# A change to a kernel

A Trainium2 kernel in raw Bass. Each change is traced through the code before it is run; then its result is given, and at the end why.

## The inputs

From the reference program:

~~~python
kernel_name = 'mk_conv_preact_d1_conv_nchw384_946706'
_drawn_inputs = setup_inputs
def setup_inputs(seed: int = 0):
    np.random.seed(seed)
    _w = jnp.asarray
    def _rec_inputs():
        import jax
        import jax.numpy as jnp
        _gk = jax.random.key(seed)
        x = -4.65e-05 + 0.9999 * jax.random.normal(jax.random.fold_in(_gk, 1), (32, 384, 64, 64), jnp.float32)
        return x
    x = _rec_inputs()
    def _L0_conv_setup():
        import jax, jax.numpy as jnp
        from jax import lax
        import numpy as np
        H, W = (64, 64)
        K = 5
        SIGMA = 0.5
        CHAN_PER_POS = 8
        INIT_STRIDE = 16
        BATCH = 32
        def _num_offsets(h, w, s):
            ny = (h - s) // s * 2 + 1
            nx = (w - s) // s * 2 + 1
            return (ny, nx, ny * nx - 1)
        def _displace(x, off_int):
            _, _, _, h, w = x.shape
            def shift_one(xp, dxy):
                dx, dy = (dxy[0], dxy[1])
                ys = jnp.arange(h) - dy
                xs = jnp.arange(w) - dx
                ym = (ys >= 0) & (ys < h)
                xm = (xs >= 0) & (xs < w)
                ysc = jnp.clip(ys, 0, h - 1)
                xsc = jnp.clip(xs, 0, w - 1)
                out = xp[:, :, ysc][:, :, :, xsc]
                return out * (ym[:, None] & xm[None, :]).astype(xp.dtype)
            return jax.vmap(shift_one, in_axes=(1, 0), out_axes=1)(x, off_int)
        key = jax.random.key(seed)
        k1, k2 = jax.random.split(key)
        ny, nx, npos = _num_offsets(H, W, INIT_STRIDE)
        C = npos * CHAN_PER_POS
        x = jax.random.normal(k1, (BATCH, C, H, W), dtype=jnp.float32)
        offs = []
        for ih in range(-(ny // 2), ny // 2 + 1):
            for iw in range(-(nx // 2), nx // 2 + 1):
                if ih == 0 and iw == 0:
                    continue
                offs.append([iw * INIT_STRIDE, ih * INIT_STRIDE])
        offset = jnp.asarray(np.array(offs, dtype=np.float32))
        offset = offset + jax.random.uniform(k2, offset.shape, dtype=jnp.float32, minval=-0.4, maxval=0.4)
        return {'x': x, 'offset': offset}
    _L0_conv_all = _L0_conv_setup()
    _L0_conv_in = {k: v for k, v in _L0_conv_all.items() if k in ('offset', )}
    del _L0_conv_all
    return {
        "x": x,
        "L0_conv_offset": _L0_conv_in["offset"],
    }
def setup_inputs(seed=0):
    import zlib
    import numpy as np
    out = dict(_drawn_inputs(seed))
    spreads = {}
    factors = {}
    for name, (base, spread) in spreads.items():
        noise = np.random.default_rng([zlib.crc32(name.encode()), seed]).standard_normal(out[name].shape)
        drawn = base * np.exp(spread * noise) if base else spread * noise
        out[name] = jnp.asarray(drawn.astype(out[name].dtype))
    for name, factor in factors.items():
        out[name] = (out[name] * factor).astype(out[name].dtype)
    return out
~~~

## The kernel

This version passes the check below. Lines that stand in the diff are not repeated here, as marked.

~~~python
import concourse.bass as bass
from concourse import mybir
from contextlib import ExitStack
F32 = mybir.dt.float32
I32 = mybir.dt.int32
ALU = mybir.AluOpType
ACT = mybir.ActivationFunctionType
AX = mybir.AxisListType
BATCH, CH, HW = 32, 384, 64
P = 128
POSITIONS = 48
B = 2
LANES = 4
R = 4
BLOCKS = HW // R
SUPER = 24
NSUPER = CH // SUPER
Q = SUPER // LANES
POS = 3
QP = Q // POS
GROUPS = 2
QG = Q // GROUPS
ROW = R * HW
STEP = Q * ROW
HALF = QG * ROW
CHUNK = 2 * ROW
CHUNKS = QG
# ... lines 28 to 35 stand in the diff
EPS = 1e-5
ROUND = 12582912.0
FAR = 200.0
OUT = 1024.0
def displaced_conv(nc: bass.Bass, x: bass.AP, offset: bass.AP, out: bass.AP):
    def tiled(a):
        return a.rearrange("(m b) (s q a) (h r) w -> m b s (a h) q (r w)", b=B, s=NSUPER, q=Q, a=LANES, r=R)
    x_t, out_t = tiled(x), tiled(out)
    off_row = offset.rearrange("(o p) k -> o (p k)", o=1)
    with ExitStack() as ctx:
        def sb(name, shape, dt=F32):
            return ctx.enter_context(nc.sbuf_tensor(name, shape, dt))
        def sem(name):
            return ctx.enter_context(nc.semaphore(name))
# ... lines 50 to 65 stand in the diff
        ax = sb("ax", [P, POS, HW])
        lane_i = sb("lane_i", [P, 1], I32)
        lane = sb("lane", [P, 1])
        half_lane = sb("half_lane", [P, 1])
        low_a = sb("low_a", [P, 1])
        low = sb("low", [P, 1])
        image = sb("image", [P, 1])
        same = sb("same", [P, B])
        back = sb("back", [P, 1])
        column_i = sb("column_i", [P, P // B, B], I32)
        column = sb("column", [P, P // B, B])
        grid_i = sb("grid_i", [P, KINDS, HW], I32)
        grid = sb("grid", [P, KINDS, HW])
        src_i = sb("src_i", [P, KINDS], I32)
        src = sb("src", [P, KINDS])
        off = sb("off", [P, POSITIONS, 2])
        offc = sb("offc", [P, POSITIONS, 2])
        rnd_a = sb("rnd_a", [P, POSITIONS, 2])
        rnd = sb("rnd", [P, POSITIONS, 2])
        sub = sb("sub", [P, POSITIONS, 2])
        tap = sb("tap", [P, TAPS, POSITIONS * 2])
        tap_sq = sb("tap_sq", [P, TAPS, POSITIONS * 2])
        tap_e = sb("tap_e", [P, TAPS, POSITIONS * 2])
        tap_sum = sb("tap_sum", [P, POSITIONS, 2])
        tap_inv = sb("tap_inv", [P, POSITIONS, 2])
        shift5 = sb("shift5", [P, POSITIONS, KINDS])
        sub5 = sb("sub5", [P, POSITIONS, KINDS])
        gain = sb("gain", [P, POSITIONS])
        place5 = sb("place5", [P, POSITIONS, KINDS])
        ok_lo = sb("ok_lo", [P, POSITIONS, KINDS])
        ok_hi = sb("ok_hi", [P, POSITIONS, KINDS])
        valid5 = sb("valid5", [P, POSITIONS, KINDS])
        far5 = sb("far5", [P, POSITIONS, KINDS])
        place = sb("place", [P, POSITIONS, KINDS])
        t_int = sb("t_int", [P, POS, KINDS, HW])
        t_full = sb("t_full", [P, POS, KINDS, HW])
        t_isq = sb("t_isq", [P, POS, KINDS, HW])
        t_fsq = sb("t_fsq", [P, POS, KINDS, HW])
        t_exp = sb("t_exp", [P, POS, KINDS, HW])
        t_msk = sb("t_msk", [P, POS, KINDS, HW])
        next_ax = sb("next_ax", [P, POS, HW])
        yp = ctx.enter_context(nc.psum_tensor("yp", [P, LANES, 512], F32))
        xp = ctx.enter_context(nc.psum_tensor("xp", [P, 4, 2, ROW], F32))
        loaded = [sem(f"loaded{i}") for i in range(SLOTS)]
# ... lines 110 to 117 stand in the diff
        norm0_ready = sem("norm0_ready")
        norm1_ready = sem("norm1_ready")
        norm1_free = sem("norm1_free")
        y_done = sem("y_done")
# ... lines 122 to 128 stand in the diff
        prep = sem("prep")
        taps_sq = sem("taps_sq")
        taps_exp = sem("taps_exp")
        dist_ready = sem("dist_ready")
        sq_ready = sem("sq_ready")
        exp_ready = sem("exp_ready")
# ... lines 135 to 146 stand in the diff
            def superblock(c, head=False, tail=False):
                for s in range(STEPS):
                    step(c, s, head, tail)
            superblock(0, head=True)
            with nc_engine[0].Fori(1, NSUPER - 1) as c:
                superblock(c)
            superblock(NSUPER - 1, tail=True)
        nc_engine = [None]
        @block.sync
        def _(sync):
            sync.dma_start(off[:, :, :], off_row.to_broadcast([P, 2 * POSITIONS])).then_inc(off_loaded, 16)
            def load(c, s):
                for b in range(B):
                    sync.dma_start(xin[b:P:B, s], x_t[s, b, c]).then_inc(loaded[s], 16)
            for s in range(SLOTS):
                load(0, s)
            with sync.Fori(1, NSUPER) as c:
                for s in range(SLOTS):
                    sync.wait_ge(stored[s], 16 * B * c)
                    load(c, s)
            for s in range(SLOTS):
                sync.wait_ge(stored[s], 16 * B * NSUPER)
        @block.gpsimd
        def _(pool):
            nc_engine[0] = pool
            for a in range(LANES):
                rows = slice(32 * a, 32 * a + 32)
                pool.iota(grid_i[rows, 0:R, :], pattern=[[1, R], [-1, R], [-R, BLOCKS]], base=0,
                          channel_multiplier=R // B).then_inc(consts, 1)
                pool.iota(src_i[rows, 0:R], pattern=[[1, R]], base=0, channel_multiplier=R // B).then_inc(consts, 1)
                pool.iota(lane_i[rows], pattern=[[0, 1]], base=0, channel_multiplier=1).then_inc(consts, 1)
            pool.wait_ge(consts, 3 * LANES)
            pool.iota(column_i[:], pattern=[[0, P // B], [1, B]], base=0, channel_multiplier=0).then_inc(consts, 1)
            pool.wait_ge(consts, 3 * LANES + 1)
            for q in range(QP):
                rows = slice(64 * q, 64 * q + 64)
                pool.iota(grid_i[rows, R:KINDS, :], pattern=[[0, 1], [-1, HW]], base=0,
                          channel_multiplier=1).then_inc(consts, 1)
                pool.iota(src_i[rows, R:KINDS], pattern=[[0, 1]], base=0, channel_multiplier=1).then_inc(consts, 1)
            pool.wait_ge(consts, IOTAS)
            pool.memset(mhalf[:, :], -0.5).then_inc(filled, 1)
            def whole_distances(c):
                if c is 0:
                    pool.wait_ge(shifts, 1)
                else:
                    pool.wait_ge(made, c)
                pool.tensor_tensor(t_int[:], grid[:, None, :, :].to_broadcast([P, POS, KINDS, HW]),
                                   place[:, bass.ds(POS * c, POS), :].unsqueeze(3).to_broadcast([P, POS, KINDS, HW]),
                                   ALU.add).then_inc(dist_ready, 1)
            def full_distances(c):
                pool.wait_ge(dist_ready, 2 * c + 1)
                pool.tensor_tensor(t_full[:], t_int[:],
                                   sub5[:, bass.ds(POS * c, POS), :].unsqueeze(3).to_broadcast([P, POS, KINDS, HW]),
                                   ALU.add).then_inc(dist_ready, 1)
# ... lines 201 to 239 stand in the diff
                                   rstd[:, cv, col:col + 1], bias[:, cv, col:col + 1],
# ... lines 241 to 265 stand in the diff
            run(step)
        @block.vector
        def _(dve):
            nc_engine[0] = dve
            n = [0]
            def own(ins):
                n[0] += 1
                ins.then_inc(prep, 1)
            def settle():
                dve.wait_ge(prep, n[0])
            def tsc(o, i, s1, s2, op0, op1):
                own(nc.vector.tensor_scalar(o, i, s1, s2, op0, op1))
            def shift_and_fraction():
                dve.wait_ge(consts, IOTAS)
                own(nc.vector.tensor_copy(lane[:], lane_i[:]))
                own(nc.vector.tensor_copy(column[:], column_i[:]))
                own(nc.vector.tensor_copy(grid[:], grid_i[:]))
                own(nc.vector.tensor_copy(src[:], src_i[:]))
                settle()
                tsc(half_lane[:], lane[:], 0.5, -0.25, ALU.mult, ALU.add)
                settle()
                tsc(low_a[:], half_lane[:], ROUND, 0.0, ALU.add, ALU.add)
                settle()
                tsc(low[:], low_a[:], -ROUND, 0.0, ALU.add, ALU.add)
                settle()
                own(nc.vector.scalar_tensor_tensor(out=image[:], in0=low[:], scalar=-2.0, in1=lane[:],
                                                   op0=ALU.mult, op1=ALU.add))
                settle()
                own(nc.vector.tensor_copy(same[:, 1:2], image[:]))
                tsc(same[:, 0:1], image[:], -1.0, 1.0, ALU.mult, ALU.add)
                tsc(back[:], image[:], -float(R // B), 0.0, ALU.mult, ALU.add)
                settle()
                nc.vector.tensor_scalar(ones[:].rearrange("p (n b) -> p n b", b=B), column[:], image[:, 0:1],
                                        1.0 / (CHUNKS * P // B), ALU.is_equal, ALU.mult).then_inc(filled, 1)
                tsc(grid[:, 0:R], grid[:, 0:R], back[:, 0:1], 0.0, ALU.add, ALU.add)
                tsc(src[:, 0:R], src[:, 0:R], back[:, 0:1], 0.0, ALU.add, ALU.add)
                dve.wait_ge(off_loaded, 16)
                tsc(offc[:], off[:], FAR, -FAR, ALU.min, ALU.max)
                settle()
                tsc(rnd_a[:], offc[:], ROUND, 0.0, ALU.add, ALU.add)
                settle()
                tsc(rnd[:], rnd_a[:], -ROUND, 0.0, ALU.add, ALU.add)
                settle()
                own(nc.vector.tensor_tensor(sub[:], offc[:], rnd[:], ALU.subtract))
                for kind in range(KINDS):
                    own(nc.vector.tensor_copy(shift5[:, :, kind], rnd[:, :, 1 if kind < R else 0]))
                settle()
                for kind in range(KINDS):
                    own(nc.vector.tensor_copy(sub5[:, :, kind], sub[:, :, 1 if kind < R else 0]))
                for k in range(TAPS):
                    tsc(tap[:, k, :], sub[:].rearrange("p n k -> p (n k)"), float(k - TAPS // 2), 0.0, ALU.add, ALU.add)
                own(nc.vector.tensor_tensor(place5[:], shift5[:],
                                            src[:, None, :].to_broadcast([P, POSITIONS, KINDS]), ALU.add))
                settle()
                nc.vector.engine_nop().then_inc(taps_sq, 1)
                tsc(ok_lo[:], place5[:], 0.0, 0.0, ALU.is_ge, ALU.add)
                tsc(ok_hi[:], place5[:], float(HW - 1), 0.0, ALU.is_le, ALU.add)
                settle()
                own(nc.vector.tensor_tensor(valid5[:], ok_lo[:], ok_hi[:], ALU.mult))
                settle()
                tsc(far5[:], valid5[:], -OUT, OUT, ALU.mult, ALU.add)
                settle()
# ... lines 328 to 337 stand in the diff
                own(nc.vector.tensor_tensor(gain[:], tap_inv[:, :, 0], tap_inv[:, :, 1], ALU.mult))
                settle()
            def values(c):
                dve.wait_ge(exp_ready, c + 1)
                if c is not 0:
                    dve.wait_ge(next_ax_ready, c)
                    dve.wait_ge(next_ay_ready, B * c)
                nc.vector.scalar_tensor_tensor(out=t_msk[:].rearrange("p a k w -> p (a k w)"),
                                               in0=t_isq[:].rearrange("p a k w -> p (a k w)"), scalar=4.0,
                                               in1=t_exp[:].rearrange("p a k w -> p (a k w)"),
                                               op0=ALU.is_le, op1=ALU.mult).then_inc(made, 1)
            def swap_rows(c):
                if c is not 0:
# ... lines 351 to 413 stand in the diff
                if not start:
                    add_x(t - 1, s_old, 0)
                if more:
                    statistics(c_far, far, 2)
                if not start:
# ... lines 419 to 428 stand in the diff
                add_x(TOTAL - 1, STEPS - 1, part)
        @block.scalar
        def _(act):
            nc_engine[0] = act
            act.wait_ge(taps_sq, 1)
            nc.scalar.activation(tap_sq[:], tap[:], ACT.Square).then_inc(taps_sq, 1)
            act.wait_ge(taps_sq, 2)
            nc.scalar.activation(tap_e[:], tap_sq[:], ACT.Exp, scale=-2.0).then_inc(taps_exp, 1)
            def square(c, part):
                source, target = ((t_int, t_isq), (t_full, t_fsq))[part]
                act.wait_ge(dist_ready, 2 * c + part + 1)
                nc.scalar.activation(target[:], source[:], ACT.Square).then_inc(sq_ready, 1)
            def exponential(c):
                act.wait_ge(sq_ready, 2 * c + 2)
                nc.scalar.activation(t_exp[:], t_fsq[:], ACT.Exp, scale=-2.0).then_inc(exp_ready, 1)
            def fill_rows(c, part):
# ... lines 445 to 459 stand in the diff
                                     ACT.Identity, bias=bias[:, cv, col:col + 1],
                                     scale=rstd[:, cv, col:col + 1]).then_inc(norm0_ready, 1)
            def copy_y(t, v, first):
                act.wait_ge(y_done, t + 1)
                if not first:
                    act.wait_ge(x_done, ADDS * (t - 1))
                nc.scalar.activation(y[:, v].rearrange("p k r a m -> p a (k r) m"),
                                     yp[:, :, 0:POS * P].rearrange("p a (n m) -> p a n m", m=32),
                                     ACT.Copy).then_inc(y_ready, 1)
            square(0, 0)
            square(0, 1)
            exponential(0)
            act.wait_ge(filled, FILLS)
            for part in range(B):
# ... lines 474 to 497 stand in the diff
            run(step)
            for s in range(STEPS - BEHIND, STEPS):
# ... lines 500 to 577 stand in the diff
    import concourse.bacc as _bacc
    from concourse import mybir as _mybir
    from concourse.bass_utils import run_bass_kernel_spmd as _run
    nc = _bacc.Bacc("TRN2", target_bir_lowering=False, num_devices=1)
    arrays, args = {}, []
    for name in _INS:
        a = _np.ascontiguousarray(inputs[name])
        arrays[f"in_{name}_dram"] = a
        args.append(nc.dram_tensor(f"in_{name}_dram", a.shape, _mybir.dt.from_np(a.dtype), kind="ExternalInput").ap())
    args.append(nc.dram_tensor("out_dram", (BATCH, CH, HW, HW), F32, kind="ExternalOutput").ap())
    displaced_conv(nc, *args)
    r = _run(nc, [arrays], core_ids=[0])
    return r.results[0]["out_dram"]
~~~

## The check

Each version is built for the chip and then run in the instruction-level simulator with its race detector on. The run must end, and the outputs must be finite and agree with the reference within bounds. A version can fail by a data race, a semaphore race, a deadlock, NaN or inf, wrong values, a read of memory that it has not written, or a refusal by the build. The simulator fills memory that was never written with NaN and refuses most reads of bytes that still belong to an earlier tile. The race detector takes semaphore waits and drains, with what follows from them, as order. Queue order serves between TensorE's matmuls and transposes, except in the row-tile case below; on another engine it does not order a compute instruction's write after an earlier compute instruction's read, whatever the distance. It also counts as data races, when nothing orders them, two engines on one PSUM bank and 32-partition quadrant, reads included; two matmuls from different row tiles of one tiling mode into one bank and quadrant; and two Pool instructions in which different Q7 cores both read or both write the same 16 partitions, the cores being counted from each operand's start partition. A wait on an engine's compute instruction covers its earlier compute instructions. Most reads of SBUF or PSUM bytes last written under another tensor's name are refused, padding included.

## Change 1, to the kernel above

~~~diff
--- before.py
+++ after.py
@@ -28,8 +28,10 @@
 STEPS = BATCH // B
 TOTAL = NSUPER * STEPS
 SLOTS = 16
-QUAD = 4
-AHEAD = 10
+PAIR = 2
+LEAD = 2
+AHEAD = PAIR * (LEAD + 1)
+RING = 4
 BEHIND = 2
 KINDS = R + 1
 TAPS = 5
@@ -50,16 +52,17 @@
         xin = sb("xin", [P, SLOTS, Q, ROW])
         norm = sb("norm", [P, 2, R, Q * HW])
         y = sb("y", [P, 2, POS, R, LANES, 32])
-        stats = sb("stats", [P, 4, 2, CHUNKS, 3 * GROUPS])
-        both = sb("both", [P, 2, QUAD * GROUPS, 3])
-        mean_sq = sb("mean_sq", [P, 2, QUAD * GROUPS])
-        minus_mean = sb("minus_mean", [P, 2, QUAD * GROUPS])
-        inner = sb("inner", [P, 2, QUAD * GROUPS])
-        spread = sb("spread", [P, 2, QUAD * GROUPS])
-        var = sb("var", [P, 2, QUAD * GROUPS])
-        rstd = sb("rstd", [P, 2, QUAD * GROUPS])
-        bias = sb("bias", [P, 2, QUAD * GROUPS])
-        mhalf = sb("mhalf", [P, QUAD * GROUPS])
+        stats = sb("stats", [P, RING, PAIR, CHUNKS, 3 * GROUPS])
+        summands = sb("summands", [P, PAIR, CHUNKS, 3 * GROUPS])
+        both = sb("both", [P, 2, PAIR * GROUPS, 3])
+        mean_sq = sb("mean_sq", [P, 2, PAIR * GROUPS])
+        minus_mean = sb("minus_mean", [P, 2, PAIR * GROUPS])
+        inner = sb("inner", [P, 2, PAIR * GROUPS])
+        spread = sb("spread", [P, 2, PAIR * GROUPS])
+        var = sb("var", [P, 2, PAIR * GROUPS])
+        rstd = sb("rstd", [P, 2, PAIR * GROUPS])
+        bias = sb("bias", [P, 2, PAIR * GROUPS])
+        mhalf = sb("mhalf", [P, PAIR * GROUPS])
         ones = sb("ones", [P, P])
         next_ay = sb("next_ay", [P, POS, R, P])
         ay = sb("ay", [P, POS, R, P])
@@ -110,8 +113,12 @@
         stored = [sem(f"stored{i}") for i in range(SLOTS)]
         off_loaded = sem("off_loaded")
         bn_done = sem("bn_done")
-        stats_ready = sem("stats_ready")
+        summands_free = sem("summands_free")
+        copied = sem("copied")
+        first_summands = sem("first_summands")
+        summands_ready = sem("summands_ready")
         stat_summed = sem("stat_summed")
+        first_sums = sem("first_sums")
         sums_ready = sem("sums_ready")
         small = sem("small")
         coef_ready = sem("coef_ready")
@@ -122,7 +129,8 @@
         y_ready = sem("y_ready")
         x_started = sem("x_started")
         x_done = sem("x_done")
-        result_ready = sem("result_ready")
+        result0_ready = sem("result0_ready")
+        result1_ready = sem("result1_ready")
         consts = sem("consts")
         filled = sem("filled")
         shifts = sem("shifts")
@@ -135,12 +143,13 @@
         made = sem("made")
         next_ax_ready = sem("next_ax_ready")
         next_ay_ready = sem("next_ay_ready")
-        mats_ready = sem("mats_ready")
+        mats_ready = [sem(f"mats{k}_ready") for k in range(POS)]
         ax_ready = sem("ax_ready")
         block = ctx.enter_context(nc.Block())
         SMALLS = 6
         ADDS = 2
-        MATS = POS
+        PAIRS = TOTAL // PAIR
+        SPARE = 2
         IOTAS = 2 * LANES + 1 + LANES + 2 * 2
         FILLS = 2
         def run(step):
@@ -201,39 +210,51 @@
             def column_matrices(c):
                 pool.wait_ge(made, c + 1)
                 if c is not 0:
-                    pool.wait_ge(ax_ready, c)
+                    pool.wait_ge(ax_ready, STEPS * c)
                 pool.tensor_tensor(next_ax[:], t_msk[:, :, R, :],
                                    gain[:, bass.ds(POS * c, POS)].unsqueeze(2).to_broadcast([P, POS, HW]),
                                    ALU.mult).then_inc(next_ax_ready, 1)
-            def square_means(pair, j):
-                pool.wait_ge(bn_done, 2 * CHUNKS * (pair + 1))
-                means = stats[:, j].rearrange("p t n s -> p (t n) s")
-                pool.tensor_tensor(means[:, :, 0:6:3], means[:, :, 1:6:3], means[:, :, 1:6:3],
-                                   ALU.mult).then_inc(stats_ready, 1)
-            def coefficients(quad, v, used=True):
+            def make_summands(pair, j, early=False):
+                pool.wait_ge(bn_done, PAIR * CHUNKS * (pair + 1))
+                if pair is not 0:
+                    pool.wait_ge(stat_summed, pair)
+                pool.sem_inc(summands_free, 1)
+                source = stats[:, j].rearrange("p t n (g f) -> p (t n g) f", f=3)
+                target = summands[:].rearrange("p t n (g f) -> p (t n g) f", f=3)
+                pool.tensor_scalar(target[:, :, 1:3], source[:, :, 1:3], 1.0, 0.0, ALU.mult, ALU.add).then_inc(copied, 1)
+                pool.wait_ge(copied, pair + 1)
+                ready = pool.tensor_tensor(target[:, :, 0:1], source[:, :, 1:2], source[:, :, 1:2], ALU.mult)
+                if early:
+                    ready.then_inc(first_summands, 1)
+                else:
+                    ready.then_inc(summands_ready, PAIR)
+            def coefficients(pair, v, early=False, used=True):
                 mean = both[:, v, :, 1]
-                pool.wait_ge(sums_ready, 2 * (quad + 1))
+                if early:
+                    pool.wait_ge(first_sums, pair + 1)
+                else:
+                    pool.wait_ge(sums_ready, PAIR * (pair - 1))
                 if used:
-                    pool.wait_ge(norm0_ready, QUAD * (quad - 1))
-                    pool.wait_ge(norm1_ready, QUAD * (quad - 1))
+                    pool.wait_ge(norm0_ready, PAIR * (pair - 1))
+                    pool.wait_ge(norm1_ready, PAIR * (pair - 1))
                 pool.tensor_tensor(mean_sq[:, v], mean, mean, ALU.mult).then_inc(small, 1)
                 pool.tensor_scalar(minus_mean[:, v], mean, -1.0, 0.0, ALU.mult, ALU.add).then_inc(small, 1)
                 pool.tensor_scalar(inner[:, v], both[:, v, :, 2], 2.0 / CHUNK, EPS, ALU.mult,
                                    ALU.add).then_inc(small, 1)
-                pool.wait_ge(small, SMALLS * quad + 3)
+                pool.wait_ge(small, SMALLS * pair + 3)
                 pool.tensor_tensor(spread[:, v], inner[:, v], both[:, v, :, 0], ALU.add).then_inc(small, 1)
-                pool.wait_ge(small, SMALLS * quad + 4)
+                pool.wait_ge(small, SMALLS * pair + 4)
                 pool.tensor_tensor(var[:, v], spread[:, v], mean_sq[:, v], ALU.subtract).then_inc(small, 1)
-                pool.wait_ge(small, SMALLS * quad + 5)
+                pool.wait_ge(small, SMALLS * pair + 5)
                 pool.tensor_tensor(rstd[:, v], var[:, v], mhalf[:, :], ALU.pow).then_inc(small, 1)
-                pool.wait_ge(small, SMALLS * quad + 6)
+                pool.wait_ge(small, SMALLS * pair + 6)
                 pool.tensor_tensor(bias[:, v], minus_mean[:, v], rstd[:, v], ALU.mult).then_inc(coef_ready, 1)
-            def normalise(t, s, quad, first=False):
-                pool.wait_ge(coef_ready, quad + 1)
+            def normalise(t, s, pair, first=False):
+                pool.wait_ge(coef_ready, pair + 1)
                 if not first:
                     pool.wait_ge(y_done, t - 1)
                 pool.sem_inc(norm1_free, 1)
-                cv, col = s // QUAD % 2, GROUPS * (s % QUAD) + 1
+                cv, col = s // PAIR % 2, GROUPS * (s % PAIR) + 1
                 cols = slice(QG * HW, 2 * QG * HW)
                 pool.tensor_scalar(norm[:, s % 2, :, cols].rearrange("p r (q w) -> p q r w", w=HW),
                                    xin[:, s, QG:].rearrange("p q (r w) -> p q r w", w=HW),
@@ -241,25 +262,26 @@
                                    ALU.mult, ALU.add).then_inc(norm1_ready, 1)
             whole_distances(0)
             full_distances(0)
-            square_means(0, 0)
-            square_means(1, 1)
-            coefficients(0, 0, used=False)
+            make_summands(0, 0, early=True)
+            coefficients(0, 0, early=True, used=False)
+            normalise(0, 0, 0, first=True)
             column_matrices(0)
-            normalise(0, 0, 0, first=True)
-            square_means(2, 2)
-            square_means(3, 3)
+            make_summands(1, 1, early=True)
             def step(c, s, head, tail):
-                t, quad = STEPS * c + s, QUAD * c + s // QUAD
+                t, p = STEPS * c + s, STEPS // PAIR * c + s // PAIR
                 if not (tail and s == STEPS - 1):
-                    normalise(t + 1, (s + 1) % STEPS, QUAD * c + (s + 1) // QUAD, first=head and s == 0)
-                if s % 2 == 0 and not (tail and s // 2 + 4 >= STEPS // 2):
-                    square_means(STEPS // 2 * c + s // 2 + 4, s // 2 % 4)
-                if s % QUAD == 1 and not (tail and s // QUAD + 1 >= STEPS // QUAD):
-                    coefficients(quad + 1, (s // QUAD + 1) % 2, used=not (head and s < QUAD))
+                    normalise(t + 1, (s + 1) % STEPS, STEPS // PAIR * c + (s + 1) // PAIR, first=head and s == 0)
+                if head and s == 0:
+                    coefficients(1, 1, early=True, used=False)
+                if not (tail and s // PAIR + LEAD >= STEPS // PAIR):
+                    if s % PAIR == 0:
+                        make_summands(p + LEAD, (s // PAIR + LEAD) % RING)
+                    else:
+                        coefficients(p + LEAD, (s // PAIR + LEAD) % 2)
                 if not tail:
                     if s == 2:
                         whole_distances(c + 1)
-                    if s == 3:
+                    if s == 4:
                         full_distances(c + 1)
                     if s == 10:
                         column_matrices(c + 1)
@@ -328,10 +350,11 @@
                 own(nc.vector.tensor_tensor(place[:], shift5[:], far5[:], ALU.add))
                 settle()
                 nc.vector.engine_nop().then_inc(shifts, 1)
-            def all_gains():
+            def gain_sums():
                 dve.wait_ge(taps_exp, 1)
                 own(nc.vector.tensor_reduce(tap_sum[:].rearrange("p n k -> p (n k)"),
                                             tap_e[:].rearrange("p t m -> p m t"), AX.X, ALU.add))
+            def all_gains():
                 settle()
                 own(nc.vector.reciprocal(tap_inv[:], tap_sum[:]))
                 settle()
@@ -351,63 +374,70 @@
                     dve.wait_ge(y_done, STEPS * c)
                 dve.wait_ge(next_ay_ready, B * (c + 1))
                 for k in range(POS):
-                    nc.vector.tensor_copy(ay[:, k], next_ay[:, k]).then_inc(mats_ready, 1)
+                    nc.vector.tensor_copy(ay[:, k], next_ay[:, k]).then_inc(mats_ready[k], STEPS)
             def swap_columns(c):
                 dve.wait_ge(next_ax_ready, c + 1)
                 if c is not 0:
                     dve.wait_ge(x_done, ADDS * STEPS * c)
-                nc.vector.tensor_copy(ax[:], next_ax[:]).then_inc(ax_ready, 1)
+                nc.vector.tensor_copy(ax[:], next_ax[:]).then_inc(ax_ready, STEPS)
             def statistics(c, s, n, pair=None):
                 if n == 0:
                     dve.wait_ge(loaded[s], 16 * B * (c + 1))
                 if pair is not None:
-                    dve.wait_ge(stat_summed, pair - 3)
-                nc.vector.bn_stats(stats[:, s // 2 % 4, s % 2, n, :],
+                    if isinstance(pair, int) and pair < RING + LEAD:
+                        dve.wait_ge(first_summands, pair - RING + 1)
+                    else:
+                        dve.wait_ge(summands_ready, PAIR * (pair - RING + 1 - LEAD))
+                nc.vector.bn_stats(stats[:, s // PAIR % RING, s % PAIR, n, :],
                                    xin[:, s].rearrange("p (g q) f -> p q f g", g=GROUPS)[:, n]).then_inc(bn_done, 1)
-            def sums(pair, j, read=None):
-                n = 2 * GROUPS
-                if read is not None:
-                    dve.wait_ge(coef_ready, read)
+            def sums(pair, v, early=False, read=False):
+                if read:
+                    dve.wait_ge(coef_ready, pair - 1)
                 dve.wait_ge(stat_summed, pair + 1)
-                nc.vector.tensor_reduce(both[:, j // 2, n * (j % 2):n * (j % 2 + 1)].rearrange("p (t g) f -> p t (g f)", t=2),
-                                        xp[:, 3, 1, 0:n * 9].rearrange("p (t n e) -> p t e n", t=2, n=CHUNKS),
-                                        AX.X, ALU.add).then_inc(sums_ready, 1)
+                ready = nc.vector.tensor_reduce(
+                    both[:, v].rearrange("p (t g) f -> p t (g f)", t=PAIR),
+                    xp[:, 3, 1, 0:PAIR * GROUPS * 9].rearrange("p (t n e) -> p t e n", t=PAIR, n=CHUNKS), AX.X, ALU.add)
+                if early:
+                    ready.then_inc(first_sums, 1)
+                else:
+                    ready.then_inc(sums_ready, PAIR)
             def add_x(t, s, part):
                 dve.wait_ge(x_done, ADDS * t + part + 1)
                 if part == 0:
                     at = xin[:, s, 4:6, :]
-                    nc.vector.tensor_tensor(at, xp[:, 2:4, 0], at, ALU.add).then_inc(result_ready, 1)
+                    nc.vector.tensor_tensor(at, xp[:, 2:4, 0], at, ALU.add).then_inc(result0_ready, 1)
                 else:
                     at = xin[:, s, 0:4, :].rearrange("p (k h) f -> p h k f", h=QP)
-                    nc.vector.tensor_tensor(at, xp[:, 0:2], at, ALU.add).then_inc(result_ready, 1)
-            shift_and_fraction()
-            for s in range(QUAD):
+                    nc.vector.tensor_tensor(at, xp[:, 0:2], at, ALU.add).then_inc(result1_ready, 1)
+            def all_statistics(s):
                 for part in range(CHUNKS):
                     statistics(0, s, part)
-            sums(0, 0)
-            sums(1, 1)
+            shift_and_fraction()
+            nc.vector.engine_nop().then_inc(result0_ready, SPARE)
+            nc.vector.engine_nop().then_inc(result1_ready, SPARE)
+            all_statistics(0)
+            all_statistics(1)
+            gain_sums()
+            sums(0, 0, early=True)
             all_gains()
             values(0)
+            all_statistics(2)
             swap_columns(0)
             swap_rows(0)
-            for s in range(QUAD, 2 * QUAD):
-                for part in range(CHUNKS):
-                    statistics(0, s, part)
-            for s in range(2 * QUAD, AHEAD):
-                for part in range(CHUNKS):
-                    statistics(0, s, part, pair=4 if part == 0 and s == 2 * QUAD else None)
-            sums(2, 2)
-            sums(3, 3)
-            nc.vector.engine_nop().then_inc(result_ready, ADDS)
+            all_statistics(3)
+            sums(1, 1, early=True)
+            all_statistics(4)
+            all_statistics(5)
             def step(c, s, head, tail):
-                t, quad = STEPS * c + s, QUAD * c + s // QUAD
+                t, p = STEPS * c + s, STEPS // PAIR * c + s // PAIR
                 start = head and s == 0
                 far = (s + AHEAD) % STEPS
                 c_far = c + (s + AHEAD) // STEPS
                 more = not (tail and s + AHEAD >= STEPS)
                 s_old = (s - 1) % SLOTS
+                ring_used = far % PAIR == 0 and not (head and s + AHEAD < PAIR * RING)
                 if more:
-                    statistics(c_far, far, 0, STEPS // 2 * c + (s + AHEAD) // 2 if far % 2 == 0 else None)
+                    statistics(c_far, far, 0, p + LEAD + 1 if ring_used else None)
                     statistics(c_far, far, 1)
                 if s == STEPS - 1 and not tail:
                     swap_rows(c + 1)
@@ -419,10 +449,9 @@
                     add_x(t - 1, s_old, 1)
                 if s == 0 and not head:
                     swap_columns(c)
-                if s % 2 == 0 and not (tail and s // 2 + 4 >= STEPS // 2):
-                    sums(STEPS // 2 * c + s // 2 + 4, s // 2 % 4,
-                         read=quad + 1 if s % QUAD == 0 else None)
-                if not tail and s == 8:
+                if s % PAIR == 0 and not (tail and s // PAIR + LEAD >= STEPS // PAIR):
+                    sums(p + LEAD, (s // PAIR + LEAD) % 2, read=True)
+                if not tail and s == 9:
                     values(c + 1)
             run(step)
             for part in range(ADDS):
@@ -445,15 +474,15 @@
                 if part == 0:
                     act.wait_ge(made, c + 1)
                     if c is not 0:
-                        act.wait_ge(mats_ready, MATS * c)
+                        act.wait_ge(mats_ready[POS - 1], STEPS * c)
                 nc.scalar.activation(next_ay[:].rearrange("p n r (m b) -> p n (r m) b", b=B)[:, :, :, part],
                                      t_msk[:, :, 0:R].rearrange("p n r m -> p n (r m)"), ACT.Identity,
                                      scale=same[:, part:part + 1]).then_inc(next_ay_ready, 1)
-            def normalise(t, s, quad, first):
-                act.wait_ge(coef_ready, quad + 1)
+            def normalise(t, s, pair, first):
+                act.wait_ge(coef_ready, pair + 1)
                 if not first:
                     act.wait_ge(y_done, t - 1)
-                cv, col = s // QUAD % 2, GROUPS * (s % QUAD)
+                cv, col = s // PAIR % 2, GROUPS * (s % PAIR)
                 cols = slice(0, QG * HW)
                 nc.scalar.activation(norm[:, s % 2, :, cols].rearrange("p r (q w) -> p q r w", w=HW),
                                      xin[:, s, 0:QG].rearrange("p q (r w) -> p q r w", w=HW),
@@ -474,24 +503,25 @@
                 fill_rows(0, part)
             normalise(0, 0, 0, True)
             def store(c, s, t):
-                act.wait_ge(result_ready, ADDS * (t + 2))
+                act.wait_ge(result0_ready, SPARE + t + 1)
+                act.wait_ge(result1_ready, SPARE + t + 1)
                 for b in range(B):
                     act.dma_start(out_t[s, b, c], xin[b:P:B, s]).then_inc(stored[s], 16)
             def step(c, s, head, tail):
                 t = STEPS * c + s
-                nxt = (s + 1) % STEPS
-                q_next = QUAD * c + (s + 1) // QUAD
                 if not (tail and s == STEPS - 1):
-                    normalise(t + 1, nxt, q_next, head and s == 0)
+                    normalise(t + 1, (s + 1) % STEPS, STEPS // PAIR * c + (s + 1) // PAIR, head and s == 0)
                 copy_y(t, s % 2, head and s <= 1)
                 if s >= BEHIND:
                     store(c, s - BEHIND, t - BEHIND)
                 elif not head:
                     store(c - 1, s - BEHIND + STEPS, t - BEHIND)
                 if not tail:
-                    if 4 <= s < 6:
-                        square(c + 1, s - 4)
+                    if s == 4:
+                        square(c + 1, 0)
                     if s == 6:
+                        square(c + 1, 1)
+                    if s == 7:
                         exponential(c + 1)
                     if 10 <= s < 10 + B:
                         fill_rows(c + 1, s - 10)
@@ -500,78 +530,86 @@
                 store(NSUPER - 1, s, TOTAL - STEPS + s)
         @block.tensor
         def _(pe):
-            def sum_stats(pair, j, t=None):
-                pe.wait_ge(stats_ready, pair + 1)
-                if t is not None:
-                    pe.wait_ge(result_ready, ADDS * t + 1)
-                if pair is not 0:
-                    pe.wait_ge(sums_ready, pair)
-                nc.tensor.matmul(xp[:, 3, 1, 0:2 * GROUPS * 9], ones[:, :],
-                                 stats[:, bass.ds(j, 1)].rearrange("p v t g s -> p (v t g s)"),
+            def sum_stats():
+                nc.tensor.matmul(xp[:, 3, 1, 0:PAIR * GROUPS * 9], ones[:, :],
+                                 summands[:].rearrange("p t n s -> p (t n s)"),
                                  start=True, stop=True).then_inc(stat_summed, 1)
-            def y_products(t, v, first=False, c=None):
-                if not first:
-                    pe.wait_ge(y_ready, t)
-                for k in range(POS):
-                    if k < GROUPS:
-                        pe.wait_ge((norm0_ready, norm1_ready)[k], t + 1)
-                    if c is not None:
-                        pe.wait_ge(mats_ready, MATS * c + k + 1)
-                    for r in range(R):
-                        for m in range(2):
-                            cols, outs = slice(P * k + 64 * m, P * k + 64 * m + 64), slice(64 * m, 64 * m + 64)
-                            for a in range(LANES):
-                                rows = slice(32 * a, 32 * a + 32)
-                                last = nc.tensor.matmul(yp[outs, a, P * k:P * (k + 1)], norm[rows, v, r, cols],
-                                                        ay[rows, k, r, :], start=(r == 0), stop=(r == R - 1))
-                last.then_inc(y_done, 1)
-            def x_products(t, v, pair=None, column_set=None):
-                pe.wait_ge(result_ready, ADDS * t + 1)
-                if pair is not None:
-                    pe.wait_ge(sums_ready, pair + 1)
-                if column_set is not None:
-                    pe.wait_ge(ax_ready, column_set)
-                pe.wait_ge(y_ready, t + 1)
+            def y_product(k, v):
+                for r in range(R):
+                    for a in range(LANES):
+                        rows = slice(32 * a, 32 * a + 32)
+                        last = nc.tensor.matmul(yp[:, a, P * k:P * (k + 1)], norm[rows, v, r, P * k:P * (k + 1)],
+                                                ay[rows, k, r, :], start=(r == 0), stop=(r == R - 1))
+                if k == POS - 1:
+                    last.then_inc(y_done, 1)
+            def x_product(k, v):
+                for r in range(R):
+                    for h, m in ((0, 0), (1, 0), (0, 1), (1, 1)):
+                        rows, outs = slice(64 * h, 64 * h + 64), slice(64 * m, 64 * m + 64)
+                        last = nc.tensor.matmul(xp[outs, 2 * (k // 2) + h, k % 2, HW * r:HW * (r + 1)],
+                                                y[rows, v, k, r].rearrange("p a m -> p (a m)")[:, outs], ax[rows, k],
+                                                start=True, stop=True)
+                if k > 0:
+                    last.then_inc(x_done, 1)
+            def x_products(v, results):
                 pe.sem_inc(x_started, 1)
-                for k in (2, 0, 1):
-                    if k == 0:
-                        pe.wait_ge(result_ready, ADDS * (t + 1))
-                        pe.sem_inc(x_started, 1)
-                    for r in range(R):
-                        for h, m in ((0, 0), (1, 0), (0, 1), (1, 1)):
-                            rows, outs = slice(64 * h, 64 * h + 64), slice(64 * m, 64 * m + 64)
-                            last = nc.tensor.matmul(xp[outs, 2 * (k // 2) + h, k % 2, HW * r:HW * (r + 1)],
-                                                    y[rows, v, k, r].rearrange("p a m -> p (a m)")[:, outs], ax[rows, k],
-                                                    start=True, stop=True)
-                    if k > 0:
-                        last.then_inc(x_done, 1)
-            def two_steps(c, i, j, first=False, more=True):
-                t = STEPS * c + 2 * i
-                pair = STEPS // 2 * c + i + 4 if more else None
-                y_products(t, 0, first, c)
-                if not first:
-                    x_products(t - 1, 1)
+                x_product(2, v)
+                pe.wait_ge(result1_ready, results)
+                pe.sem_inc(x_started, 1)
+                x_product(0, v)
+                x_product(1, v)
+            def begin_y(number, evicted):
+                if evicted is not None:
+                    pe.wait_ge(y_ready, evicted)
+                pe.wait_ge(norm0_ready, number)
+                pe.wait_ge(mats_ready[0], number)
+                y_product(0, 0)
+            def two_steps(one, head=False, more=True, last=False):
+                two, three = one + 1, one + 2
+                if not isinstance(one, int):
+                    two, three = pe.snap(two), pe.snap(three)
+                pe.wait_ge(norm1_ready, one)
+                pe.wait_ge(mats_ready[1], one)
+                y_product(1, 0)
+                pe.wait_ge(mats_ready[2], one)
+                y_product(2, 0)
+                if not head:
+                    pe.wait_ge(result0_ready, one)
+                    x_products(1, one)
+                    if more:
+                        pe.wait_ge(summands_ready, one)
+                        pe.wait_ge(result0_ready, two)
+                        sum_stats()
+                pe.wait_ge(y_ready, one)
+                pe.wait_ge(norm0_ready, two)
+                y_product(0, 1)
+                pe.wait_ge(norm1_ready, two)
+                y_product(1, 1)
+                y_product(2, 1)
+                if head:
+                    pe.wait_ge(first_summands, LEAD)
+                    sum_stats()
+                    pe.wait_ge(first_sums, LEAD)
+                    pe.wait_ge(summands_ready, one)
+                    sum_stats()
                 if more:
-                    sum_stats(pair, j, None if first else t)
-                y_products(t + 1, 1)
-                x_products(t, 0, pair, c + 1)
+                    pe.wait_ge(sums_ready, one)
+                pe.wait_ge(ax_ready, one)
+                pe.wait_ge(result0_ready, two)
+                x_products(0, two)
+                if not last:
+                    begin_y(three, two)
             pe.wait_ge(filled, FILLS)
-            for j in range(4):
-                sum_stats(j, j)
-            two_steps(0, 0, 0, first=True)
-            with pe.Fori(1, 4) as j:
-                two_steps(0, j, j)
-            with pe.Fori(0, 4) as j:
-                two_steps(0, j + 4, j)
-            with pe.Fori(1, NSUPER - 1) as c:
-                with pe.Fori(0, 2) as h:
-                    with pe.Fori(0, 4) as j:
-                        two_steps(c, 4 * h + j, j)
-            with pe.Fori(0, 4) as j:
-                two_steps(NSUPER - 1, j, j)
-            with pe.Fori(0, 4) as j:
-                two_steps(NSUPER - 1, j + 4, j, more=False)
-            x_products(TOTAL - 1, 1)
+            pe.wait_ge(first_summands, 1)
+            sum_stats()
+            begin_y(1, None)
+            two_steps(1, head=True)
+            with pe.Fori(PAIR + 1, PAIR * (PAIRS - LEAD) + 1, PAIR) as one:
+                two_steps(one)
+            for p in range(PAIRS - LEAD, PAIRS):
+                two_steps(PAIR * p + 1, more=False, last=p == PAIRS - 1)
+            pe.wait_ge(result0_ready, TOTAL + 1)
+            x_products(1, TOTAL + 1)
 _INS = ["x", "L0_conv_offset"]
 def kernel(**inputs):
     import numpy as _np
~~~

### Trace

1. Hunks in order.
   - Constants: `QUAD` goes; `PAIR=2`, `LEAD=2`, `AHEAD=6`, `RING=4` come in.
   - Buffers: `stats` keeps four ring entries, `summands` is new, and the coefficient buffers shrink to `PAIR*GROUPS=4` columns.
   - Semaphores: `result_ready` splits in two, `mats_ready` becomes three, and `first_*`, `copied` and `summands_*` are new.
   - Pool: `make_summands` replaces `square_means`; `coefficients` runs per pair.
   - Vector: `statistics`, `sums`, `add_x`, the prologue and the swap increments change.
   - Scalar: `store`, the square and exponential steps and the `mats_ready` wait change.
   - Tensor: `y_product` uses 128 output columns; `begin_y` and `two_steps` carry the waits; the tail is rewritten.

2. Stats ring. Could `bn_stats` overwrite an unread entry? Pair 4 (t=2) waits `first_summands>=1`, which is pair 0. Pair 5 waits for 2. Pair 6 waits `summands_ready>=2*(6-5)=2`, which pair 2 supplies. In general pair q waits 2(q-5), and pair q-4 brings the count to 2(q-5). `(s//2+2)%4` matches the writer's index. Closed.

3. Summands. Each partition is written whole under its own name: fields 1:3 by `tensor_scalar`, field 0 by `tensor_tensor`, all 36 values. `stat_summed>=pair` orders the next overwrite after the matmul. The matmul reads 2*3*6=36 columns, `PAIR*GROUPS*9=36`, and `both[:, v]` takes 2x6. Shapes agree.

4. Head. Tensor sums pair 0, then y(0) and y(1), then waits `first_summands>=2`. Does pair 1's sum wait for the Vector read of pair 0's? Pool waited `first_sums>=1` in `coefficients(0)` before `make_summands(1)`, so the order follows. `first_sums>=2` and `summands_ready>=1` then precede pair 2. Pool's `normalise(1)` comes before `coefficients(1)`, so y(1) can run. Vector reaches slots 4 and 5 after `sums(1)`, so `make_summands(2)` gets `bn_done=18`. No cycle.

5. Coefficients. `sums(pair)` waits `coef_ready>=pair-1`, the previous user of that half of `both`. `coefficients(pair)` waits `sums_ready>=2(pair-1)` and norm counts 2(pair-1), covering slots up to 2pair-3. Pair 2 needs 2, and the middle pair 60 needs 118. `small` rises by six a pair. These hold.

6. PSUM. `y_product` uses row tile a into bank a only, so the 128-column form brings no two row tiles into one bank. Each k finishes its four r before the next `start` clears the bank's bits, and the Trainium skill's PSUM page says only bits are cleared, not data. In bank 3, `sum_stats` waits `result0_ready>=two`; with `SPARE=2` that is `add_x(t-1,0)`. The following x(t) waits `sums_ready>=one`. Closed.

7. Matrices. y(t) for t=16 waits `mats_ready[0]>=17`, met by the second increment of 16. `swap_rows(1)` at Vector step 15 waits `y_done>=16`, and y(15) precedes `begin_y` on Tensor. x(16) waits `ax_ready>=17`, given after `swap_columns(1)`, which waits `x_done>=32`; x(15) precedes that. Distances and fills: `whole_distances` at s=2, `full_distances` at 4, squares at 4 and 6, exponential at 7, values at 9, fills at 10 and 11. Each but the second fill carries its own wait, with no backward dependency.

8. Middle trip, `one=101`, t=100. `begin_y(101,100)` waited `y_ready>=100`, so x(99) may read `y[:,1]` from `copy_y(99)`. Then `y_ready>=101` is waited before y(101) and x(100). The end calls `begin_y(103,102)` with `y_ready>=102`, which covers x(101) in the following trip. So the odd x product gets its y order only from the `evicted` wait in `begin_y`.

9. Last trips. The loop runs `one` 3 to 251, then 253 and 255 in Python. For 255, t=254, `last=True`. Waits: `result0_ready>=255`, x(253), `y_ready>=255`, y(255), `ax_ready>=255`, `result0_ready>=256`, x(254). The `if not last:` line skips `begin_y`, so no `y_ready>=256` is issued. The final lines are `pe.wait_ge(result0_ready, TOTAL + 1)` and `x_products(1, TOTAL + 1)`.

10. Does anything else order `copy_y(255)` before x(255)? `result0_ready>=257` means 2+254+1, which is `add_x(254,0)`. `result1_ready>=257` is `add_x(254,1)`. Vector step 255 in the tail has no statistics, swaps, sums or values; its `add_x` waits only on `x_done` of x(254). x(254) depended on `y_ready>=255`, that is `copy_y(254)`. Scalar's `copy_y(255)` waits `y_done>=256` and `x_done>=508`, then writes `y[:,1]` and increments `y_ready` to 256, which nobody waits for. The removed `x_products` held `pe.wait_ge(y_ready, t + 1)`, which supplied 256. The read of `y[:,1]` by x(255) is therefore unordered against Scalar's write.

11. Remaining places. `store` waits `SPARE+t+1` on both result semaphores, which are exactly `add_x(t,0)` and `add_x(t,1)`. Loads wait on stores of slots sixteen steps back. No deadlock appears there, and the final stores get their counts.

12. Weighing. The ring, head, bank 3 and matrix swaps close. The one open place is the last odd step: Tensor reads `y[:,1]` without the 256th `y_ready`. If the copy is late, stale y of step 253 enters the last result, but the missing order exists on every schedule, so the race detector should name it first. The forecast is a data race on `y` between the last Scalar copy and the last x products.

Verdict before the run: it fails with a data race (chance of passing: 4 in 100).

### Result

The version failed with a data race.

~~~text
RaceCondition: Single-core race (core 0)
READ(y) without proper synchronization with prior op WRITE(y) which is Activation instruction #1100, but this READ is only synchronized with Activation instructions through #1097.
Prior Instruction I-2683 : ACT Activation wait:S[x_done]>=508 out=[dt.float32@y_set+1536:[[3072, 128], [32, 4], [128, 12], [1, 32]]] in=[dt.float32@yp_set:[[2048, 128], [512, 4], [1, 384]], 0, 1, 0] func=ActivationFunctionType.Copy  update:S[y_ready]++1
Current Instruction I-3511 :  PE Matmult out=[dt.float32@xp_set+1024:[[2048, 64], [1, 64]]] in=[dt.float32@ax_set+128:[[192, 64], [1, 64]], dt.float32@y_set+2560:[[3072, 64], [1, 64]]] start_tensor_calc=True stop_tensor_calc=True tile_size=(64, 64) tile_position=(0, 0) 
~~~

## Trying a fix

Steps 9 and 10 found this fault. Activation #1100 is `copy_y(255)`, with its wait `x_done>=508`; the Matmult reads `y` at offset 2560, the second half, in the final `x_products(1, TOTAL + 1)`. The repair must supply `y_ready>=256`, `TOTAL`, before that call.

~~~diff
--- before.py
+++ after.py
@@ -609,4 +609,5 @@
             for p in range(PAIRS - LEAD, PAIRS):
                 two_steps(PAIR * p + 1, more=False, last=p == PAIRS - 1)
+            pe.wait_ge(y_ready, TOTAL)
             pe.wait_ge(result0_ready, TOTAL + 1)
             x_products(1, TOTAL + 1)
~~~

`copy_y` increments `y_ready` once for each of 256 steps, so the new wait asks for exactly the last copy. That copy needs `y_done>=256` and `x_done>=508`, both supplied by earlier Tensor instructions, so no cycle arises. Every other odd product already follows the wait in `begin_y`. The remaining risk is a second fault near the end, such as in the last adds or stores, whose waits count out exactly. Chance of passing: 93 in 100.

The patched version passed the check.

The pass confirms that one `y_ready` count was missing and that no second fault stood behind it in the simulator; the patched version was not run on a chip. The patch cures the fault. It stands directly before the only product left and asks for the copy which that product reads, so it adds no needless order and gives up no part of the change. No other printed place needs the same mend.

## Why change 1 failed

The rule that decides the case is that engines run in parallel and are ordered only through semaphores, as the Trainium skill's architecture page states. Before the change, each call of `x_products` carried its own `y_ready` wait, the closing call included, so skipping other work could not remove it. A chip could read step 253's `y` if the copy is late. How often it would is not run.

The trace in hindsight. The forecast was right. Step 10 decided it, after step 8 had located the odd product's only y order in `begin_y` and step 9 had shown that the last trip skips it. The patched version's pass also supports, in the simulator, the closures of steps 2 to 7 and 11 on the ring, head, bank 3 and matrix swaps, since it leaves that code as it was; no run tested those hunks alone. The trace named no second fault, and the verdict did not rest on left-out lines.

To carry over. When a wait is moved from a consumer into the start of the next iteration's work, check the last iteration, where that work is skipped, and find which remaining wait, on the producer's own semaphore or through another engine's, orders the final producer before its consumer.
